# A change to a kernel

A Trainium2 kernel in raw Bass. Each change is traced through the code before it is run; then its result is given, and at the end why.

## The inputs

From the reference program:

~~~python
kernel_name = 'mk_cond_resid_d2_seqx_r2_30b40a'
~~~

The reference program's inputs, by name, type and shape:

~~~text
x: float32 [8, 512, 512]
fside_16xSxS_0: float32 [16, 512, 512]
cond_64: float32 [8, 64]
mask_BxS_bk0: bool [8, 512]
L0_cond_g_in: float32 [512]
L0_cond_null_attn_bias: float32 [16]
L0_cond_Wq: float32 [512, 1024]
L0_cond_Wkv: float32 [512, 128]
L0_cond_Wo: float32 [1024, 512]
L0_cond_g_out: float32 [512]
L1_cond_wt: float32 [8, 512]
L1_cond_wg: float32 [8, 64]
L1_cond_w_gate: float32 [8, 512, 256]
L1_cond_w_up: float32 [8, 512, 256]
L1_cond_w_down: float32 [8, 256, 512]
L1_cond_sw_gate: float32 [512, 512]
L1_cond_sw_up: float32 [512, 512]
L1_cond_sw_down: float32 [512, 512]
~~~

## The kernel

This version passes the check below. Parts that the changes do not touch are left out, as marked.

~~~python
import concourse.bass as bass
from concourse import mybir
from contextlib import ExitStack
F32 = mybir.dt.float32
F32R = mybir.dt.float32r
I32 = mybir.dt.int32
U8 = mybir.dt.uint8
U32 = mybir.dt.uint32
ALU = mybir.AluOpType
ACT = mybir.ActivationFunctionType
AX = mybir.AxisListType
P = 128
B, S, D = 8, 512, 512
H, DH = 16, 64
INNER = H * DH
TB = S // P
T = B * TB
DC = D // P
IC = INNER // P
E, M, TOPK = 8, 256, 2
SM = 2 * M
SC = SM // P
# ... lines 23 to 28 stand in the diff
MASKED = 2.0 ** 120
BANK = 512
# ... lines 31 to 36 left out
EARLY_B = 2
def build(nc, x, fside, cond, mask, g_in, null_bias, Wq, Wkv, Wo, g_out,
          wt, wg, w_gate, w_up, w_down, sw_gate, sw_up, sw_down, out):
    dram = {
        "q_hi": nc.dram_tensor("q_hi_d", (B, INNER, S), F32, kind="Internal").ap(),
        "q_lo": nc.dram_tensor("q_lo_d", (B, INNER, S), F32, kind="Internal").ap(),
        "k_hi": nc.dram_tensor("k_hi_d", (B, DH, S), F32, kind="Internal").ap(),
        "k_lo": nc.dram_tensor("k_lo_d", (B, DH, S), F32, kind="Internal").ap(),
        "mask": nc.dram_tensor("mask_d", (1, B * S), F32, kind="Internal").ap(),
        "oT": nc.dram_tensor("oT_d", (T, P, INNER), F32, kind="Internal").ap(),
        "x1": nc.dram_tensor("x1_d", (B * S, D), F32, kind="Internal").ap(),
        "w_hi": nc.dram_tensor("w_hi_d", (E, P, EW), F32, kind="Internal").ap(),
        "w_lo": nc.dram_tensor("w_lo_d", (E, P, EW), F32, kind="Internal").ap(),
        "ys": nc.dram_tensor("ys_d", (SLOT_TILES * P, D), F32, kind="Internal").ap(),
    }
    with ExitStack() as ctx:
        psum = ctx.enter_context(nc.psum_tensor("psum", [P, 8 * BANK], F32))
        ident = ctx.enter_context(nc.sbuf_tensor("ident", [P, P], F32))
        pow_half = ctx.enter_context(nc.sbuf_tensor("pow_half", [P, TB], F32))
        eps = ctx.enter_context(nc.sbuf_tensor("eps", [P, TB], F32))
        spare = {eng: ctx.enter_context(nc.sbuf_tensor(f"spare_{eng}", [1, TB], F32)) for eng in ("dve", "pool")}
        constants_set = ctx.enter_context(nc.semaphore("constants_set"))
        stage_constants(nc, ident, pow_half, eps, constants_set)
        logits = ctx.enter_context(nc.sbuf_tensor("logits", [P, T, E], F32))
        route = {
            "weights": ctx.enter_context(nc.sbuf_tensor("top_weights", [P, TOPK, T], F32)),
            "slots": ctx.enter_context(nc.sbuf_tensor("slots", [P, TOPK, T], I32)),
            "tokens": ctx.enter_context(nc.sbuf_tensor("slot_tokens", [P, SLOT_TILES], I32)),
            "experts": ctx.enter_context(nc.sbuf_tensor("tile_experts", [1, SLOT_TILES], I32)),
            "ends": ctx.enter_context(nc.sbuf_tensor("expert_ends", [1, E], I32)),
        }
        wo_x1 = ctx.enter_context(nc.sbuf_tensor("wo_x1", [P, IC * D], F32))
        wo_stage = wo_x1[:].rearrange("p (c n) -> p c n", c=IC)
        x1 = [wo_x1[:, i * TB * D:(i + 1) * TB * D].rearrange("p (t d) -> p t d", t=TB) for i in range(2)]
        x1_loaded = [ctx.enter_context(nc.semaphore(f"x1_loaded{i}")) for i in range(2)]
# ... lines 72 to 80 left out
        shared = {half: [ctx.enter_context(nc.sbuf_tensor(f"shared_{half}{n}", [P, DC, SM], F32R)) for n in range(3)]
                  for half in ("hi", "lo")}
        stage_output(nc, x, cond, wo_stage, wo_loaded, g_out, wt, wg, sw_gate, sw_up, sw_down, shared, dram, psum,
                     ident, pow_half, eps, spare, logits, x1, x1_loaded)
        partial = ctx.enter_context(nc.sbuf_tensor("partial", [P, EARLY_B * TB, D], F32))
# ... lines 86 to 97 stand in the diff
        eng.dma_start(experts[:, at + n * EW:at + (n + 1) * EW].bitcast(F32), dram[half][e]
                      ).then_inc(experts_loaded[e % PLACES], 16)
def bank(psum, i):
    return psum[:, i * BANK:(i + 1) * BANK]
# ... lines 102 to 104 left out
def stage_constants(nc, ident, pow_half, eps, constants_set):
    with nc.Block() as block:
        @block.gpsimd
        def _(pool):
            pool.memset(ident[:], 0.0).then_inc(constants_set, 1)
# ... lines 110 to 114 left out
def stage_project(nc, x, fside, cond, mask, g_in, null_bias, Wq, Wkv, dram, psum, resident, wo_x1, ident, pow_half,
                  eps, spare, values, null_value):
    with ExitStack() as ctx:
        def sb(name, shape, dt=F32):
            return ctx.enter_context(nc.sbuf_tensor(name, shape, dt))
        def sem(name):
            return ctx.enter_context(nc.semaphore(name))
# ... lines 122 to 429 left out
def stage_attend(nc, cond, w_gate, w_up, w_down, dram, psum, resident, ident, spare, values, Wo, wo_stage,
                 wo_loaded):
    RING, LEAD = 8, 7
    with ExitStack() as ctx:
        def sb(name, shape, dt=F32):
            return ctx.enter_context(nc.sbuf_tensor(name, shape, dt))
        def sem(name):
            return ctx.enter_context(nc.semaphore(name))
# ... lines 438 to 730 left out
def stage_output(nc, x, cond, wo_stage, wo_loaded, g_out, wt, wg, sw_gate, sw_up, sw_down, shared, dram, psum, ident,
                 pow_half, eps, spare, logits, x1_in, x1_loaded):
    with ExitStack() as ctx:
        def sb(name, shape, dt=F32):
            return ctx.enter_context(nc.sbuf_tensor(name, shape, dt))
        def sem(name):
            return ctx.enter_context(nc.semaphore(name))
# ... lines 738 to 746 left out
        x1 = [sb(f"x1_{i}", [P, D]) for i in range(2)]
# ... lines 748 to 782 left out
        def known(t):
            return isinstance(t, int)
# ... lines 785 to 833 left out
            def step(t, k, m):
                pool.wait_ge(ln_moments, t + 1)
                pool.tensor_tensor(out=rstd[:, k:k + 1], in0=moments[:, k, 1:2], in1=eps[:, 0:1], op=ALU.add
                                   ).then_inc(ln_shifted, 1)
                pool.wait_ge(ln_shifted, t + 1)
                pool.tensor_tensor(out=rstd[:, k:k + 1], in0=rstd[:, k:k + 1], in1=pow_half[:, 0:1], op=ALU.pow
                                   ).then_inc(ln_rstd, 1)
                pool.wait_ge(y_ready, t + 1)
                pool.tensor_tensor(out=x1[k][:], in0=x1[k][:], in1=g_rows[:], op=ALU.mult).then_inc(y_scaled, 1)
                pool.wait_ge(y_scaled, t + 1)
                pool.wait_ge(x_loaded[k], 16 * m + 16)
                pool.tensor_tensor(out=x1[k][:], in0=x1[k][:], in1=x_in[k][:], op=ALU.add).then_inc(x1_ready, 1)
# ... lines 846 to 900 left out
            def step(t, k, m):
                if not (known(t) and t + 1 >= T):
                    split_high(t + 1, 1 - k, m + k)
                if not (known(t) and t == 0):
                    copy_x1T(t - 1)
                if known(t) and t in SPLIT_AT:
                    n = SPLIT_AT[t]
                    act.wait_ge(shared_loaded[n], 16)
                    act.activation(shared["hi"][n][:], w_stage[n % 2][:], ACT.Copy).then_inc(shared_hi_ready, 1)
# ... lines 910 to 916 left out
        def _(pe):
# ... lines 918 to 946 left out
            def step(t, k, m):
                if not (known(t) and t < 2):
                    route(t - 2)
                project(t, k)
                if not (known(t) and t == 0):
                    transpose_x1(t - 1, 1 - k)
                if known(t) and t == 1:
                    group_logits()
            steps(pe, step)
# ... lines 956 to 962 stand in the diff
        def sem(name):
            return ctx.enter_context(nc.semaphore(name))
        NTE = [P, T, E]
        PAIRS = TOPK * T
        HOT = 8
        GROUPS = PAIRS // HOT
        expert_no, row_no, tile_no = sb("expert_no", [P, E]), sb("row_no", [P, P]), sb("tile_no", [P, SLOT_TILES])
        filled, token_no = sb("filled_at", [P, T]), sb("token_no", [P, TOPK * T])
        before, ones = sb("before", [P, P]), sb("ones", [P, P])
        first, second, taken, both = sb("first", NTE), sb("second", NTE), sb("taken", NTE), sb("both", NTE)
        work, shifted, totals = sb("work", NTE), sb("shifted", NTE), sb("totals", NTE)
        runs = [sb(f"runs{i}", NTE) for i in range(2)]
# ... lines 975 to 982 left out
        slot_tile, slot_row = sb("slot_tile", [P, TOPK * T]), sb("slot_row", [P, TOPK * T])
        row_hot = [sb(f"row_hot{i}", [P, HOT, P], F32R) for i in range(2)]
        tile_hot = [sb(f"tile_hot{i}", [P, HOT, SLOT_TILES], F32R) for i in range(2)]
        in_tile = [sb(f"in_tile{i}", [P, HOT, SLOT_TILES]) for i in range(2)]
        iotas, step, both_ready = sem("iotas"), sem("routing_step"), sem("both_ready")
        shifted_ready, exps_ready = sem("shifted_ready"), sem("exps_ready")
        counts_full, hot_used = sem("counts_full"), sem("hot_used")
        slots_split, row_hot_ready, in_tile_ready, tile_hot_ready = (sem("slots_split"), sem("row_hot_ready"),
                                                                     sem("in_tile_ready"), sem("tile_hot_ready"))
# ... lines 992 to 998 stand in the diff
        xT_lo = [room[:, (2 * i + 1) * DC * S:(2 * i + 2) * DC * S].rearrange("p (c n) -> p c n", c=DC) for i in range(2)]
        h_hi = room[:, 4 * DC * S:4 * DC * S + SC * S].rearrange("p (c n) -> p c n", c=SC)
        h_lo = room[:, 4 * DC * S + SC * S:4 * DC * S + 2 * SC * S].rearrange("p (c n) -> p c n", c=SC)
        leak = [sb(f"leak4_{i}", [P, S]) for i in range(2)]
# ... lines 1003 to 1005 left out
        y_bank, count_bank = [bank(psum, k) for k in (5, 6)], bank(psum, 7)
        pre_bank, total_bank, token_bank = count_bank[:, 0:T * E], count_bank[:, T * E:2 * T * E], count_bank[:, 0:SLOT_TILES]
# ... lines 1008 to 1016 left out
        def _(pool):
# ... lines 1018 to 1024 left out
            for out, pattern, channel in ((filled, [[P, T]], 0), (tile_no, [[1, SLOT_TILES]], 0),
                                          (row_no, [[1, P]], 0), (token_no, [[0, TOPK], [P, T]], 1)):
                pool.iota(out[:], pattern=pattern, base=0, channel_multiplier=channel,
# ... lines 1028 to 1040 stand in the diff
                act.wait_ge(xT_full, DC * b + c + 1)
                act.activation(xT_hi[b][:, c, :], x_bank(b, c), ACT.Copy).then_inc(xT_hi_ready, 1)
            for c in range(DC):
                split_x_high(0, c)
            for b in range(EARLY_B):
                for j in range(SC):
                    act.wait_ge(up_full, SC * b + j + 1)
                    if SC * b + j >= 2:
                        act.wait_ge(h_lo_ready, SC * b + j - 1)
                    act.activation(leak[j % 2][:], gate_bank[j % 2], ACT.Copy, scale=LEAK).then_inc(leak_ready, 1)
                    act.wait_ge(hidden_ready, SC * b + j + 1)
                    if b and j == 0:
                        act.wait_ge(y_full, TB * b)
# ... lines 1054 to 1059 stand in the diff
                    act.activation(score[:, 1, :], gap[:], ACT.Exp, scale=0.5).then_inc(exps_ready, 1)
        @block.vector
        def _(dve):
            done = [0]
            def then(instruction):
                done[0] += 1
                instruction.then_inc(step, 1)
                dve.wait_ge(step, done[0])
# ... lines 1068 to 1090 left out
            def scan_counts():
                dve.wait_ge(iotas, 9)
                dve.wait_ge(counts_full, 1)
                dve.tensor_copy(totals[:], grid(total_bank))
                then(dve.tensor_copy(runs[0][:], grid(total_bank)))
                src, far = 0, 1
                while far < T:
                    dve.tensor_copy(runs[1 - src][:, 0:far, :], runs[src][:, 0:far, :]).then_inc(step, 1)
                    done[0] += 1
                    then(dve.tensor_tensor(out=runs[1 - src][:, far:T, :], in0=runs[src][:, far:T, :],
# ... lines 1101 to 1107 stand in the diff
                then(dve.tensor_copy(ends[0][:], tiles[:]))
                end, far = 0, 1
                while far < E:
                    dve.tensor_copy(ends[1 - end][:, 0:far], ends[end][:, 0:far]).then_inc(step, 1)
# ... lines 1112 to 1114 left out
                    end, far = 1 - end, 2 * far
                return end
            def own_tiles(end):
# ... lines 1118 to 1130 left out
                then(dve.tensor_tensor(out=route["experts"][:], in0=owner[0:1, :], in1=tile_expert[:], op=ALU.add))
            def place_pairs(src, end):
# ... lines 1133 to 1140 left out
                then(dve.tensor_copy(route["slots"][:], slot_f[:]))
# ... lines 1142 to 1146 left out
                dve.tensor_copy(slot_tile[:], slot_part[:, 0, :]).then_inc(slots_split, 1)
                dve.tensor_copy(slot_row[:], slot_part[:, 1, :]).then_inc(slots_split, 1)
                dve.wait_ge(slots_split, 2)
            def weigh_pairs():
                dve.wait_ge(exps_ready, 2)
                then(dve.tensor_reduce(out=exp_sum[:], in_=exps[:], axis=AX.X, op=ALU.add))
                then(dve.reciprocal(score[:, 0, :], exp_sum[:]))
                then(dve.tensor_tensor(out=score[:, 1, :], in0=score[:, 1, :], in1=score[:, 0, :], op=ALU.mult))
                then(dve.tensor_tensor(out=norm[:], in0=score[:, 0, :], in1=score[:, 1, :], op=ALU.add))
                then(dve.tensor_scalar(out=norm[:], in0=norm[:], scalar1=TINY, scalar2=None, op0=ALU.add))
# ... lines 1157 to 1168 stand in the diff
                                  in1=slot_row[:, HOT * g:HOT * (g + 1)].unsqueeze(2).to_broadcast([P, HOT, P]),
                                  op=ALU.is_equal).then_inc(row_hot_ready, 1)
            def split_x_low(b, c):
                dve.wait_ge(xT_hi_ready, DC * b + c + 1)
                dve.tensor_tensor(out=xT_lo[b][:, c, :], in0=x_bank(b, c), in1=xT_hi[b][:, c, :].bitcast(F32),
                                  op=ALU.subtract).then_inc(xT_lo_ready, 1)
            def hide(b, j):
                n = SC * b + j + 1
                dve.wait_ge(leak_ready, n)
                dve.tensor_tensor(out=leak[j % 2][:], in0=gate_bank[j % 2], in1=leak[j % 2][:], op=ALU.max
                                  ).then_inc(leaky_ready, 1)
                dve.wait_ge(leaky_ready, n)
                dve.tensor_tensor(out=hidden[j % 2][:], in0=up_bank[j % 2], in1=leak[j % 2][:], op=ALU.mult
                                  ).then_inc(hidden_ready, 1)
# ... lines 1183 to 1192 stand in the diff
            choose_second()
# ... lines 1194 to 1230 stand in the diff
                pe.wait_ge(x1_loaded[b], 16)
                if b or c >= 2:
# ... lines 1233 to 1240 left out
            def gate_up(b, j):
                if SC * b + j >= 2:
                    pe.wait_ge(hidden_ready, SC * b + j - 1)
# ... lines 1244 to 1246 left out
                        done = three(dst[j % 2], hi[:, c, cols], lo[:, c, cols], xT_hi[b][:, c, :], xT_lo[b][:, c, :],
                                     c == 0, c == DC - 1)
# ... lines 1249 to 1255 stand in the diff
                                 j == 0, j == SC - 1)
                done.then_inc(y_full, 1)
            def count_pairs():
                pe.wait_ge(both_ready, 1)
                pe.wait_ge(iotas, 4)
                flat = both[:].rearrange("p t e -> p (t e)")
                pe.matmul(pre_bank, before[:], flat, start=True, stop=True)
                pe.matmul(total_bank, ones[:], flat, start=True, stop=True).then_inc(counts_full, 1)
            def find_tokens(g):
                pe.wait_ge(row_hot_ready, g + 1)
                pe.wait_ge(tile_hot_ready, g + 1)
                for n in range(HOT):
                    done = pe.matmul(token_bank, row_hot[g % 2][:, n, :], tile_hot[g % 2][:, n, :],
                                     start=(HOT * g + n == 0), stop=(HOT * g + n == PAIRS - 1))
                done.then_inc(hot_used, 1)
            for c in range(DC):
                transpose_x(0, c)
            pe.wait_ge(xT_lo_ready, DC)
            for j in range(SC):
                gate_up(0, j)
                transpose_x(1, j)
                if j == 1:
                    count_pairs()
            pe.wait_ge(h_lo_ready, SC)
            for t in range(TB):
                down(0, t)
            pe.wait_ge(xT_lo_ready, 2 * DC)
# ... lines 1283 to 1306 stand in the diff
        hidden = [sb(f"hidden{i}", [P, M]) for i in range(2)]
# ... lines 1308 to 1315 stand in the diff
        hT_full, hT_hi_ready, hT_lo_ready = sem("hT_full"), sem("hT_hi_ready"), sem("hT_lo_ready")
        y_full, y_copied = sem("y_full"), sem("y_copied")
# ... lines 1318 to 1332 stand in the diff
            return not (known(s) and s + 1 >= N)
        def has_last(s):
            return not (known(s) and s == 0)
        def from_third(s):
            return not (known(s) and s < 2)
        block = ctx.enter_context(nc.Block())
        @block.gpsimd
        def _(pool):
# ... lines 1341 to 1352 stand in the diff
            def make_ready(e):
                sp.wait_ge(experts_loaded[e % PLACES], 32 * (e // PLACES + 1))
                sp.sem_inc(experts_ready, 1)
# ... lines 1356 to 1359 left out
            for e in range(E - 2):
                if e + PLACES < E:
                    end = sp.value_load(route["ends"][0:1, e:e + 1], min_val=1, max_val=SLOT_TILES)
                    sp.wait_ge(y_full, end)
# ... lines 1364 to 1368 left out
        def _(act):
# ... lines 1370 to 1374 left out
            def round_hT(s, k):
                act.wait_ge(hT_full, s + 1)
                if from_third(s):
                    act.wait_ge(y_full, s - 1)
                act.activation(hT_hi[k][:].rearrange("p c n -> p (c n)"), hT_bank[k][:, 0:M], ACT.Copy
                               ).then_inc(hT_hi_ready, 1)
# ... lines 1381 to 1385 left out
            def store_y(s, k, m):
                act.wait_ge(y_full, s + 1)
                act.wait_ge(ys_stored[k], 16 * m)
                act.activation(y_out[k][:], y_bank[k], ACT.Copy).then_inc(y_copied, 1)
                act.wait_ge(y_copied, s + 1)
                act.dma_start(dram["ys"][bass.ds(s * P, P), :], y_out[k][:]).then_inc(ys_stored[k], 16)
            def step(s, k, m):
                if has_last(s):
                    round_hT(s - 1, 1 - k)
                if has_next(s):
                    round_xT(s + 1, 1 - k)
                leak_gate(s, k)
                if has_last(s):
# ... lines 1399 to 1408 stand in the diff
                dve.wait_ge(xT_hi_ready, s + 1)
                dve.tensor_tensor(out=xT_lo[k][:].rearrange("p c n -> p (c n)"), in0=xT_bank[k],
                                  in1=xT_hi[k][:].rearrange("p c n -> p (c n)").bitcast(F32), op=ALU.subtract
                                  ).then_inc(xT_lo_ready, 1)
            def lower_hT(s, k):
                dve.wait_ge(hT_hi_ready, s + 1)
                dve.tensor_tensor(out=hT_lo[k][:].rearrange("p c n -> p (c n)"), in0=hT_bank[k][:, 0:M],
                                  in1=hT_hi[k][:].rearrange("p c n -> p (c n)").bitcast(F32), op=ALU.subtract
                                  ).then_inc(hT_lo_ready, 1)
            def step(s, k, m):
# ... lines 1419 to 1427 left out
                    dve.wait_ge(hT_full, s - 1)
                dve.tensor_tensor(out=hidden[k][:], in0=up_bank[k][:, M:2 * M], in1=leak[k][:], op=ALU.mult
# ... lines 1430 to 1436 stand in the diff
                packed = pe.value_load(route["experts"][0:1, bass.ds(s, 1)], min_val=0,
                                     max_val=(PLACES - 1) * 2 * EW * E + E - 1)
                return packed % E, pe.snap(packed // E)
            def transpose_x(s, k, m):
                pe.wait_ge(xg_loaded[k], 16 * m + 16)
# ... lines 1442 to 1454 left out
            def transpose_h(s, k):
                pe.wait_ge(hidden_ready, s + 1)
                if from_third(s):
                    pe.wait_ge(hT_lo_ready, s - 1)
                for c in range(MC):
                    last = pe.transpose(hT_bank[k][:, c * P:(c + 1) * P], hidden[k][:, c * P:(c + 1) * P], ident[:])
                last.then_inc(hT_full, 1)
            def down(s, k):
                at = expert_and_place(s)[1]
                pe.wait_ge(hT_lo_ready, s + 1)
                if from_third(s):
                    pe.wait_ge(y_copied, s - 1)
                for c in range(MC):
                    last = three(y_bank[k], hT_hi[k][:, c, :], hT_lo[k][:, c, :], at + (DC + c) * D, c == 0, c == MC - 1)
                last.then_inc(y_full, 1)
            def step(s, k, m):
                e, at = expert_and_place(s)
                pe.wait_ge(experts_ready, e + 1)
# ... lines 1473 to 1480 left out
                gate_up(s, k, range(DC // 2, DC), at).then_inc(up_full, 1)
                if has_last(s):
# ... lines 1483 to 1490 stand in the diff
            return ctx.enter_context(nc.sbuf_tensor(name, shape, dt))
        def sem(name):
            return ctx.enter_context(nc.semaphore(name))
# ... lines 1494 to 1496 left out
        total = [sb(f"total{i}", [P, D])[:] for i in range(2)]
# ... lines 1498 to 1500 left out
        rows = [sb(f"picked_rows{i}", [P, TOPK], I32) for i in range(2)]
# ... lines 1502 to 1504 left out
        h_hi_ready, h_lo_ready, y_full = sem("h_hi_ready"), sem("h_lo_ready"), sem("y6_full")
        rows_ready = sem("picked_rows_ready")
        picked_loaded = [sem(f"picked_loaded{i}") for i in range(2)]
        y_added, first_added, total_ready = sem("y_added"), sem("first_added"), sem("total_ready")
        out_stored = [sem(f"out_stored{i}") for i in range(2)]
        out_rows = out.rearrange("b s d -> (b s) d")
        xT_bank, gate_bank = [bank(psum, k) for k in (0, 1)], [bank(psum, k) for k in (2, 3)]
# ... lines 1512 to 1523 stand in the diff
            return known(u) and u == 0
        def last(u):
            return known(u) and u == LAST
# ... lines 1527 to 1566 stand in the diff
                if not (known(u) and u < 2):
                    act.wait_ge(up_full, SC * u - SC)
                for c in range(DC):
                    act.wait_ge(xT_full, DC * u + c + 1)
                    act.activation(xT_hi[k][:, c, :], xT_bank[c % 2], ACT.Copy).then_inc(xT_hi_ready, 1)
            def step(u, k, m):
                for j in range(SC):
                    act.wait_ge(up_full, SC * u + j + 1)
                    if not (first(u) and j < 2):
                        act.wait_ge(h_lo_ready, SC * u + j - 1)
                    act.activation(leak[j % 2], gate_bank[j % 2], ACT.Copy, scale=LEAK).then_inc(leak_ready, 1)
                    act.wait_ge(hidden_ready, SC * u + j + 1)
                    if j == 0 and not first(u):
                        act.wait_ge(y_full, TB * u)
                    act.activation(h_hi[:, j, :], hidden[j % 2], ACT.Copy).then_inc(h_hi_ready, 1)
# ... lines 1582 to 1588 stand in the diff
                for c in chunks:
# ... lines 1590 to 1603 stand in the diff
                    dve.tensor_tensor(out=leak[j % 2], in0=gate_bank[j % 2], in1=leak[j % 2], op=ALU.max
                                      ).then_inc(leaky_ready, 1)
                    dve.wait_ge(leaky_ready, SC * u + j + 1)
                    dve.tensor_tensor(out=hidden[j % 2], in0=up_bank[j % 2], in1=leak[j % 2], op=ALU.mult
                                      ).then_inc(hidden_ready, 1)
# ... lines 1609 to 1631 stand in the diff
                pe.wait_ge(x1_loaded[k], 16 * m + 16)
                for c in chunks:
                    if not (first(u) and c < 2):
# ... lines 1635 to 1642 left out
            def down(t, js):
                rows = slice(t * P, (t + 1) * P)
                for j in js:
                    done = three(y_bank[t % 2], h_hi[:, j, rows], h_lo[:, j, rows], down_hi[:, j, :], down_lo[:, j, :],
                                 j == 0, j == SC - 1)
                return done
            def step(u, k, m):
# ... lines 1650 to 1661 left out
                pe.wait_ge(h_lo_ready, SC * u + SC - 1)
                for t in range(2):
                    if not first(u):
                        pe.wait_ge(y_added, TB * u + t - 1)
                    down(t, range(0, SC - 1))
                pe.wait_ge(h_lo_ready, SC * u + SC)
                for t in range(2):
                    down(t, range(SC - 1, SC)).then_inc(y_full, 1)
                if not last(u):
                    transpose_x(u + 1, 1 - k, m + k, range(2, DC))
                for t in range(2, TB):
# ... lines 1673 to 1679 stand in the diff
def kernel(**inputs):
    import numpy as np
# ... lines 1682 to 1693 left out
~~~

## The check

Each version is built for the chip and then run in the instruction-level simulator with its race detector on. The run must end, and the outputs must be finite and agree with the reference within bounds. A version can fail by a data race, a semaphore race, a deadlock, NaN or inf, wrong values, a read of memory that it has not written, or a refusal by the build. The simulator fills memory that was never written with NaN and refuses most reads of bytes that still belong to an earlier tile.

## Change 1, to the kernel above

~~~diff
--- before.py
+++ after.py
@@ -23,6 +23,7 @@
 MC = M // P
 G = 64
 SLOT_TILES = T * TOPK + E
+USED_TILES = SLOT_TILES - 1
 EPS = 1e-5
 TINY = 1e-20
 LEAK = 0.01
@@ -86,12 +87,25 @@
         with ExitStack() as held:
             experts = held.enter_context(nc.sbuf_tensor("expert_weights", [P, PLACES * 2 * EW], F32R))
             experts_loaded = [held.enter_context(nc.semaphore(f"experts_loaded{i}")) for i in range(PLACES)]
-            stage_route(nc, dram, psum, ident, logits, shared, route, experts, experts_loaded, x1, x1_loaded, partial)
-            stage_experts(nc, dram, psum, ident, spare, experts, experts_loaded, route, x1, x1_loaded)
+            rows = [held.enter_context(nc.sbuf_tensor(f"slot_rows{i}", [P, 1], I32)) for i in range(2)]
+            xg = [held.enter_context(nc.sbuf_tensor(f"xg{i}", [P, D], F32)) for i in range(2)]
+            rows_ready = held.enter_context(nc.semaphore("rows_ready"))
+            xg_loaded = [held.enter_context(nc.semaphore(f"xg_loaded{i}")) for i in range(2)]
+            stage_route(nc, dram, psum, ident, logits, shared, route, experts, experts_loaded, x1, x1_loaded, partial,
+                        spare, rows, xg, rows_ready, xg_loaded)
+            stage_experts(nc, dram, psum, ident, spare, experts, experts_loaded, route, x1, x1_loaded, rows, xg,
+                          rows_ready, xg_loaded)
         stage_shared(nc, dram, psum, ident, spare, shared, route, x1, x1_loaded, partial, out)
 def load_x1(eng, dram, x1, b, k, x1_loaded):
     eng.dma_start(x1[k][:], dram["x1"][bass.ds(b * S, S), :].rearrange("(t p) d -> p t d", p=P)
                   ).then_inc(x1_loaded[k], 16)
+def gather_rows(pool, dram, route, ident, spare, s, k, rows, xg, rows_ready, xg_loaded):
+    pool.tensor_copy(rows[k][:], route["tokens"][:, bass.ds(s, 1)]).then_inc(rows_ready, 1)
+    pool.wait_ge(rows_ready, s + 1)
+    pool.tensor_tensor(out=spare["pool"][:, 0:1], in0=ident[0:1, 0:1], in1=ident[0:1, 0:1], op=ALU.mult)
+    pool.indirect_dma_start(out=xg[k][:], out_offset=None, in_=dram["x1"],
+                            in_offset=bass.IndirectOffsetOnAxis(ap=rows[k][:].bitcast(U32), axis=0)
+                            ).then_inc(xg_loaded[k], 16)
 def load_expert(eng, dram, experts, e, experts_loaded):
     at = e % PLACES * 2 * EW
     for n, half in enumerate(("w_hi", "w_lo")):
@@ -956,7 +970,8 @@
             route(T - 2)
             transpose_x1(T - 1, 1)
             route(T - 1)
-def stage_route(nc, dram, psum, ident, logits, shared, route, experts, experts_loaded, x1, x1_loaded, partial):
+def stage_route(nc, dram, psum, ident, logits, shared, route, experts, experts_loaded, x1, x1_loaded, partial, spare, rows,
+                xg, rows_ready, xg_loaded):
     with ExitStack() as ctx:
         def sb(name, shape, dt=F32):
             return ctx.enter_context(nc.sbuf_tensor(name, shape, dt))
@@ -992,7 +1007,9 @@
         xT_full, xT_hi_ready, xT_lo_ready = sem("xT4_full"), sem("xT4_hi_ready"), sem("xT4_lo_ready")
         up_full, leak_ready, leaky_ready, hidden_ready = (sem("up4_full"), sem("leak4_ready"), sem("leaky4_ready"),
                                                           sem("hidden4_ready"))
-        h_hi_ready, h_lo_ready, y_full, y_added = sem("h4_hi_ready"), sem("h4_lo_ready"), sem("y4_full"), sem("y4_added")
+        h_hi_ready, h_lo_ready, y_full, y_copied = (sem("h4_hi_ready"), sem("h4_lo_ready"), sem("y4_full"),
+                                                    sem("y4_copied"))
+        tokens_ready, x_added = sem("tokens_ready"), sem("x4_added")
         at = 2 * EW
         room = experts[:, at:at + 4 * EW]
         xT_hi = [room[:, (2 * i) * DC * S:(2 * i + 1) * DC * S].rearrange("p (c n) -> p c n", c=DC) for i in range(2)]
@@ -1028,13 +1045,30 @@
                           allow_small_or_imprecise_dtypes=True).then_inc(iotas, 1)
             pool.wait_ge(iotas, 8)
             pool.memset(filled[:, 0:1], -1.0).then_inc(iotas, 1)
-            for g in range(GROUPS):
+            def tile_hots(g):
+                pool.wait_ge(slots_split, 1)
+                pool.tensor_tensor(out=in_tile[g % 2][:], in0=tile_no[:].unsqueeze(1).to_broadcast([P, HOT, SLOT_TILES]),
+                                   in1=slot_tile[:, HOT * g:HOT * (g + 1)].unsqueeze(2).to_broadcast([P, HOT, SLOT_TILES]),
+                                   op=ALU.is_equal).then_inc(in_tile_ready, 1)
                 pool.wait_ge(in_tile_ready, g + 1)
                 if g >= 2:
                     pool.wait_ge(hot_used, g - 1)
                 pool.tensor_tensor(out=tile_hot[g % 2][:], in0=in_tile[g % 2][:],
                                    in1=token_no[:, HOT * g:HOT * (g + 1)].unsqueeze(2).to_broadcast([P, HOT, SLOT_TILES]),
                                    op=ALU.mult).then_inc(tile_hot_ready, 1)
+            def add_x(b, t):
+                pool.wait_ge(y_copied, TB * b + t + 1)
+                pool.tensor_tensor(out=partial[:, TB * b + t, :], in0=partial[:, TB * b + t, :], in1=x1[b][:, t, :], op=ALU.add
+                                   ).then_inc(x_added, 1)
+            for t in range(TB):
+                add_x(0, t)
+            for g in range(GROUPS):
+                tile_hots(g)
+            pool.wait_ge(tokens_ready, 1)
+            for s in range(2):
+                gather_rows(pool, dram, route, ident, spare, s, s, rows, xg, rows_ready, xg_loaded)
+            for t in range(TB):
+                add_x(1, t)
         @block.scalar
         def _(act):
             def split_x_high(b, c):
@@ -1054,6 +1088,9 @@
                     act.activation(h_hi[:, j, :], hidden[j % 2][:], ACT.Copy).then_inc(h_hi_ready, 1)
                     if b + 1 < EARLY_B:
                         split_x_high(b + 1, j)
+                for t in range(TB):
+                    act.wait_ge(y_full, TB * b + t + 1)
+                    act.activation(partial[:, TB * b + t, :], y_bank[t % 2], ACT.Copy).then_inc(y_copied, 1)
                 if b == 0:
                     act.wait_ge(shifted_ready, 2)
                     act.activation(exps[:], shifted[:], ACT.Exp, scale=0.5).then_inc(exps_ready, 1)
@@ -1101,7 +1138,7 @@
                                            in1=runs[src][:, 0:T - far, :], op=ALU.add))
                     src, far = 1 - src, 2 * far
                 return src
-            def count_tiles():
+            def count_tiles(src):
                 then(dve.tensor_tensor(out=more[:], in0=runs[src][:, T - 1, :].unsqueeze(2).to_broadcast([P, E, T]),
                                        in1=filled[:].unsqueeze(1).to_broadcast([P, E, T]), op=ALU.is_gt))
                 then(dve.tensor_reduce(out=tiles[:], in_=more[:], axis=AX.X, op=ALU.add))
@@ -1157,12 +1194,7 @@
                 then(dve.reciprocal(exp_sum[:], norm[:]))
                 then(dve.tensor_tensor(out=route["weights"][:], in0=score[:],
                                        in1=exp_sum[:].unsqueeze(1).to_broadcast([P, TOPK, T]), op=ALU.mult))
-            def one_hot(g):
-                if g >= 2:
-                    dve.wait_ge(tile_hot_ready, g - 1)
-                dve.tensor_tensor(out=in_tile[g % 2][:], in0=tile_no[:].unsqueeze(1).to_broadcast([P, HOT, SLOT_TILES]),
-                                  in1=slot_tile[:, HOT * g:HOT * (g + 1)].unsqueeze(2).to_broadcast([P, HOT, SLOT_TILES]),
-                                  op=ALU.is_equal).then_inc(in_tile_ready, 1)
+            def row_hots(g):
                 if g >= 2:
                     dve.wait_ge(hot_used, g - 1)
                 dve.tensor_tensor(out=row_hot[g % 2][:], in0=row_no[:].unsqueeze(1).to_broadcast([P, HOT, P]),
@@ -1183,10 +1215,6 @@
                 dve.wait_ge(h_hi_ready, n)
                 dve.tensor_tensor(out=h_lo[:, j, :], in0=hidden[j % 2][:], in1=h_hi[:, j, :].bitcast(F32),
                                   op=ALU.subtract).then_inc(h_lo_ready, 1)
-            def add_x(b, t):
-                dve.wait_ge(y_full, TB * b + t + 1)
-                dve.tensor_tensor(out=partial[:, TB * b + t, :], in0=y_bank[t % 2], in1=x1[b][:, t, :], op=ALU.add
-                                  ).then_inc(y_added, 1)
             choose_first()
             for c in range(DC):
                 split_x_low(0, c)
@@ -1194,37 +1222,29 @@
             for j in range(2):
                 hide(0, j)
                 split_x_low(1, j)
+            src = scan_counts()
             hide(0, 2)
             split_x_low(1, 2)
-            src = scan_counts()
+            end = count_tiles(src)
             hide(0, 3)
             split_x_low(1, 3)
-            end = count_tiles()
-            add_x(0, 0)
             own_tiles(end)
-            add_x(0, 1)
-            add_x(0, 2)
             place_pairs(src, end)
-            add_x(0, 3)
-            one_hot(0)
+            row_hots(0)
+            row_hots(1)
             hide(1, 0)
-            one_hot(1)
+            row_hots(2)
+            row_hots(3)
             hide(1, 1)
-            one_hot(2)
+            row_hots(4)
+            row_hots(5)
             hide(1, 2)
-            one_hot(3)
+            row_hots(6)
+            row_hots(7)
             hide(1, 3)
+            dve.wait_ge(hot_used, GROUPS)
+            dve.tensor_copy(route["tokens"][:], token_bank).then_inc(tokens_ready, 1)
             weigh_pairs()
-            add_x(1, 0)
-            one_hot(4)
-            add_x(1, 1)
-            one_hot(5)
-            add_x(1, 2)
-            one_hot(6)
-            add_x(1, 3)
-            one_hot(7)
-            dve.wait_ge(hot_used, GROUPS)
-            then(dve.tensor_copy(route["tokens"][:], token_bank))
         @block.tensor
         def _(pe):
             def transpose_x(b, c):
@@ -1249,7 +1269,7 @@
                 done.then_inc(up_full, 1)
             def down(b, t):
                 if TB * b + t >= 2:
-                    pe.wait_ge(y_added, TB * b + t - 1)
+                    pe.wait_ge(y_copied, TB * b + t - 1)
                 tokens = slice(t * P, (t + 1) * P)
                 for j in range(SC):
                     done = three(y_bank[t % 2], h_hi[:, j, tokens], h_lo[:, j, tokens], down_hi[:, j, :], down_lo[:, j, :],
@@ -1283,24 +1303,20 @@
             for j in range(SC):
                 gate_up(1, j)
                 if j:
-                    find_tokens(j - 1)
+                    find_tokens(2 * j - 2)
+                    find_tokens(2 * j - 1)
+            find_tokens(6)
+            find_tokens(7)
             pe.wait_ge(h_lo_ready, 2 * SC)
-            down(1, 0)
-            down(1, 1)
-            find_tokens(3)
-            down(1, 2)
-            find_tokens(4)
-            down(1, 3)
-            for g in range(5, GROUPS):
-                find_tokens(g)
-def stage_experts(nc, dram, psum, ident, spare, experts, experts_loaded, route, x1, x1_loaded):
+            for t in range(TB):
+                down(1, t)
+def stage_experts(nc, dram, psum, ident, spare, experts, experts_loaded, route, x1, x1_loaded, rows, xg, rows_ready,
+                  xg_loaded):
     with ExitStack() as ctx:
         def sb(name, shape, dt=F32):
             return ctx.enter_context(nc.sbuf_tensor(name, shape, dt))
         def sem(name):
             return ctx.enter_context(nc.semaphore(name))
-        rows = [sb(f"slot_rows{i}", [P, 1], I32) for i in range(2)]
-        xg = [sb(f"xg{i}", [P, D]) for i in range(2)]
         xT_hi = [sb(f"xT5_hi{i}", [P, DC, P], F32R) for i in range(2)]
         xT_lo = [sb(f"xT5_lo{i}", [P, DC, P], F32R) for i in range(2)]
         leak = [sb(f"leak{i}", [P, M]) for i in range(2)]
@@ -1308,8 +1324,7 @@
         hT_hi = [sb(f"hT_hi{i}", [P, MC, P], F32R) for i in range(2)]
         hT_lo = [sb(f"hT_lo{i}", [P, MC, P], F32R) for i in range(2)]
         y_out = [sb(f"y_out{i}", [P, D]) for i in range(2)]
-        experts_ready, rows_ready = sem("experts_ready"), sem("rows_ready")
-        xg_loaded = [sem(f"xg_loaded{i}") for i in range(2)]
+        experts_ready = sem("experts_ready")
         xT_full, xT_hi_ready, xT_lo_ready = sem("xT5_full"), sem("xT5_hi_ready"), sem("xT5_lo_ready")
         up_full = sem("gate_up_full")
         leak_ready, leaky_ready, hidden_ready = sem("leak_ready"), sem("leaky_ready"), sem("hidden_ready")
@@ -1318,15 +1333,14 @@
         ys_stored = [sem(f"ys_stored{i}") for i in range(2)]
         xT_bank, up_bank = [bank(psum, k) for k in (0, 1)], [bank(psum, k) for k in (2, 3)]
         hT_bank, y_bank = [bank(psum, k) for k in (4, 5)], [bank(psum, k) for k in (6, 7)]
-        N = SLOT_TILES
+        N = USED_TILES
         def steps(eng, step):
             for s in range(4):
                 step(s, s % 2, s // 2)
-            with eng.Fori(2, N // 2 - 1) as m:
+            with eng.Fori(2, N // 2) as m:
                 for k in range(2):
                     step(2 * m + k, k, m)
-            step(N - 2, 0, N // 2 - 1)
-            step(N - 1, 1, N // 2 - 1)
+            step(N - 1, 0, N // 2)
         def known(s):
             return isinstance(s, int)
         def has_next(s):
@@ -1341,12 +1355,7 @@
             def step(s, k, m):
                 if from_third(s):
                     pool.wait_ge(xT_full, s - 1)
-                pool.tensor_copy(rows[k][:], route["tokens"][:, bass.ds(s, 1)]).then_inc(rows_ready, 1)
-                pool.wait_ge(rows_ready, s + 1)
-                pool.tensor_tensor(out=spare["pool"][:, 0:1], in0=ident[0:1, 0:1], in1=ident[0:1, 0:1], op=ALU.mult)
-                pool.indirect_dma_start(out=xg[k][:], out_offset=None, in_=dram["x1"],
-                                        in_offset=bass.IndirectOffsetOnAxis(ap=rows[k][:].bitcast(U32), axis=0)
-                                        ).then_inc(xg_loaded[k], 16)
+                    gather_rows(pool, dram, route, ident, spare, s, k, rows, xg, rows_ready, xg_loaded)
             steps(pool, step)
         @block.sync
         def _(sp):
@@ -1399,10 +1408,10 @@
                     store_y(s - 1, 1 - k, m + k - 1)
             round_xT(0, 0)
             steps(act, step)
-            round_hT(N - 1, 1)
-            store_y(N - 1, 1, N // 2 - 1)
+            round_hT(N - 1, 0)
+            store_y(N - 1, 0, N // 2)
             for k in range(2):
-                act.wait_ge(ys_stored[k], 16 * N // 2)
+                act.wait_ge(ys_stored[k], 16 * ((N + 1 - k) // 2))
         @block.vector
         def _(dve):
             def lower_xT(s, k):
@@ -1430,7 +1439,7 @@
                                   ).then_inc(hidden_ready, 1)
             lower_xT(0, 0)
             steps(dve, step)
-            lower_hT(N - 1, 1)
+            lower_hT(N - 1, 0)
         @block.tensor
         def _(pe):
             def expert_and_place(s):
@@ -1483,8 +1492,8 @@
                     down(s - 1, 1 - k)
             transpose_x(0, 0, 0)
             steps(pe, step)
-            transpose_h(N - 1, 1)
-            down(N - 1, 1)
+            transpose_h(N - 1, 0)
+            down(N - 1, 0)
 def stage_shared(nc, dram, psum, ident, spare, shared, route, x1, x1_loaded, partial, out):
     with ExitStack() as ctx:
         def sb(name, shape, dt=F32):
@@ -1512,12 +1521,12 @@
         up_bank, y_bank = [bank(psum, k) for k in (4, 5)], [bank(psum, k) for k in (6, 7)]
         (gate_hi, up_hi, down_hi), (gate_lo, up_lo, down_lo) = shared["hi"], shared["lo"]
         LAST = B - EARLY_B - 1
-        def batches(eng, step):
-            step(0, 0, EARLY_B // 2)
-            with eng.Fori(0, LAST // 2) as g:
-                step(2 * g + 1, 1, g + EARLY_B // 2)
-                step(2 * g + 2, 0, g + EARLY_B // 2 + 1)
-            step(LAST, 1, (B - 1) // 2)
+        def batches(step):
+            for u in range(LAST + 1):
+                step(u, u % 2, (u + EARLY_B) // 2)
+        TILES = [TB * b + t for u in range(LAST + 1) for b in ([u] if u < EARLY_B else []) + [u + EARLY_B]
+                 for t in range(TB)]
+        place = TILES.index
         def known(u):
             return isinstance(u, int)
         def first(u):
@@ -1527,40 +1536,37 @@
         block = ctx.enter_context(nc.Block())
         @block.sync
         def _(sp):
+            def store(b, t, rows):
+                sp.wait_ge(total_ready, place(TB * b + t) + 1)
+                sp.dma_start(out_rows[b * S + t * P:b * S + (t + 1) * P, :], rows).then_inc(out_stored[t % 2], 16)
             def step(u, k, m):
+                if u < EARLY_B:
+                    for t in range(TB):
+                        store(u, t, partial[:, TB * u + t, :])
                 b = u + EARLY_B
                 for t in range(TB):
-                    sp.wait_ge(total_ready, TB * b + t + 1)
-                    sp.dma_start(out_rows[bass.ds(b * S + t * P, P), :], total[t % 2]).then_inc(out_stored[t % 2], 16)
+                    store(b, t, total[t % 2])
                 if u + 2 <= LAST:
                     load_x1(sp, dram, x1, b + 2, k, x1_loaded)
-            for q in range(EARLY_B * TB):
-                sp.wait_ge(total_ready, q + 1)
-                sp.dma_start(out_rows[q * P:(q + 1) * P, :], partial[:, q, :]).then_inc(out_stored[q % 2], 16)
-            for u in range(LAST + 1):
-                step(u, u % 2, (u + EARLY_B) // 2)
+            batches(step)
             for k in range(2):
                 sp.wait_ge(out_stored[k], 16 * T // 2)
         @block.gpsimd
         def _(pool):
-            def gather(q, n):
-                if not (known(q) and q < 2):
-                    pool.wait_ge(total_ready, q - 1)
-                pool.tensor_copy(rows[n][:], route["slots"][:, :, bass.ds(q, 1)].rearrange("p k a -> p (k a)")
+            def gather(q):
+                n, seen = q % 2, place(q)
+                if seen >= 2:
+                    pool.wait_ge(total_ready, seen - 1)
+                pool.tensor_copy(rows[n][:], route["slots"][:, :, q:q + 1].rearrange("p k a -> p (k a)")
                                  ).then_inc(rows_ready, 1)
-                pool.wait_ge(rows_ready, q + 1)
-                pool.tensor_tensor(out=spare["pool"][:, 0:1], in0=ident[0:1, 0:1], in1=ident[0:1, 0:1], op=ALU.mult)
+                pool.wait_ge(rows_ready, seen + 1)
                 for j in range(TOPK):
                     pool.indirect_dma_start(out=picked[n][j], out_offset=None, in_=dram["ys"],
                                             in_offset=bass.IndirectOffsetOnAxis(ap=rows[n][:, j:j + 1].bitcast(U32),
                                                                                 axis=0)
                                             ).then_inc(picked_loaded[n], 16)
-            def step(u, k, m):
-                for t in range(TB):
-                    gather(TB * (u + EARLY_B) + t, t % 2)
-            for q in range(EARLY_B * TB):
-                gather(q, q % 2)
-            batches(pool, step)
+            for q in TILES:
+                gather(q)
         @block.scalar
         def _(act):
             def split_x_high(u, k):
@@ -1582,7 +1588,7 @@
                 if not last(u):
                     split_x_high(u + 1, 1 - k)
             split_x_high(0, 0)
-            batches(act, step)
+            batches(step)
         @block.vector
         def _(dve):
             def split_x_low(u, k, chunks):
@@ -1590,14 +1596,15 @@
                     dve.wait_ge(xT_hi_ready, DC * u + c + 1)
                     dve.tensor_tensor(out=xT_lo[k][:, c, :], in0=xT_bank[c % 2], in1=xT_hi[k][:, c, :].bitcast(F32),
                                       op=ALU.subtract).then_inc(xT_lo_ready, 1)
-            def add_picked(acc, n, q, h):
-                dve.wait_ge(picked_loaded[n], 16 * TOPK * (h + 1))
+            def add_picked(acc, q):
+                n = q % 2
+                dve.wait_ge(picked_loaded[n], 16 * TOPK * (place(q) // 2 + 1))
                 for j, added in enumerate((first_added, total_ready)):
                     dve.scalar_tensor_tensor(out=acc, in0=picked[n][j],
-                                             scalar=route["weights"][:, j, bass.ds(q, 1)], in1=acc,
+                                             scalar=route["weights"][:, j, q:q + 1], in1=acc,
                                              op0=ALU.mult, op1=ALU.add).then_inc(added, 1)
                     if j == 0:
-                        dve.wait_ge(first_added, q + 1)
+                        dve.wait_ge(first_added, place(q) + 1)
             def step(u, k, m):
                 for j in range(SC):
                     dve.wait_ge(leak_ready, SC * u + j + 1)
@@ -1609,23 +1616,22 @@
                     dve.wait_ge(h_hi_ready, SC * u + j + 1)
                     dve.tensor_tensor(out=h_lo[:, j, :], in0=hidden[j % 2], in1=h_hi[:, j, :].bitcast(F32),
                                       op=ALU.subtract).then_inc(h_lo_ready, 1)
-                    if first(u) and j < SC - 1:
-                        for q in range(3 * j, min(3 * j + 3, EARLY_B * TB)):
-                            add_picked(partial[:, q, :], q % 2, q, q // 2)
+                    if u < EARLY_B:
+                        add_picked(partial[:, TB * u + j, :], TB * u + j)
                 for t in range(TB):
                     if t % 2 == 0 and not last(u):
                         split_x_low(u + 1, 1 - k, range(t, t + 2))
                     n = t % 2
                     q = TB * (u + EARLY_B) + t
-                    h = TB // 2 * (u + EARLY_B) + t // 2
                     done = TB * u + t + 1
                     dve.wait_ge(y_full, done)
-                    dve.wait_ge(out_stored[n], 16 * h)
+                    if place(q) >= 2:
+                        dve.wait_ge(out_stored[n], 16 * (place(q) // 2))
                     dve.tensor_tensor(out=total[n], in0=y_bank[n], in1=x1[k][:, t, :], op=ALU.add).then_inc(y_added, 1)
                     dve.wait_ge(y_added, done)
-                    add_picked(total[n], n, q, h)
+                    add_picked(total[n], q)
             split_x_low(0, 0, range(DC))
-            batches(dve, step)
+            batches(step)
         @block.tensor
         def _(pe):
             def transpose_x(u, k, m, chunks):
@@ -1673,7 +1679,7 @@
                     pe.wait_ge(y_added, TB * u + t - 1)
                     down(t, range(0, SC)).then_inc(y_full, 1)
             transpose_x(0, 0, EARLY_B // 2, range(DC))
-            batches(pe, step)
+            batches(step)
 _INS = ['x', 'fside_16xSxS_0', 'cond_64', 'mask_BxS_bk0', 'L0_cond_g_in', 'L0_cond_null_attn_bias', 'L0_cond_Wq',
         'L0_cond_Wkv', 'L0_cond_Wo', 'L0_cond_g_out', 'L1_cond_wt', 'L1_cond_wg', 'L1_cond_w_gate', 'L1_cond_w_up',
         'L1_cond_w_down', 'L1_cond_sw_gate', 'L1_cond_sw_up', 'L1_cond_sw_down']
~~~

### Trace

1. Hunks in order.
 - `USED_TILES = SLOT_TILES - 1`, so 71 against 72.
 - `rows`, `xg`, `rows_ready`, `xg_loaded` move into `held`, and `gather_rows` becomes a helper.
 - stage_route: `y_added` is replaced by `y_copied`, `tokens_ready` and `x_added`. Pool takes the tile one-hots, the x additions and gathers 0 and 1. ACT evacuates banks 5 and 6 into `partial`. `count_tiles` takes `src`, and the DVE and PE orders change.
 - stage_experts: N=71, with new loop bounds and tails, and gathers only from the third tile.
 - stage_shared: `batches` is unrolled, tile order follows `TILES`/`place`, the partial stores are interleaved, and the pool filler op is dropped.

2. Tile count. T=32, TOPK=2, P=128, E=8. There are 8192 pairs, so the sum of ceilings is at most (8192+8*127)/128 = 71.9, hence 71. Can a picked row lie in tile 71 of `ys`, which is now unwritten? No: used tiles are 0..70. `sp.wait_ge(y_full, end)` asks at most 71, and `y_full` reaches 71.

3. Loop. `steps` gives 0..3, then m=2..34 gives 4..69, then `step(N - 1, 0, N // 2)` is s=70=2*35. `has_next(70)` is false. `store_y(70, 0, 35)` waits `ys_stored[0]` >= 560, its 35 earlier stores. The final waits are 16*36 for k=0 and 16*35 for k=1, matching 36 even and 35 odd tiles. The tails `round_hT`, `lower_hT`, `transpose_h` and `down` all use slot 0.

4. Gathers across the stages. In stage_route s=0,1 raise `rows_ready` to 2 and each `xg_loaded[k]` to 16. Later, s=2 passes `pool.wait_ge(xT_full, s - 1)` at 1, copies, and waits for `rows_ready` 3. Slot 0 of `xg` is free because tile 0 is transposed, and `rows[0]` because its DMA has landed. PE waits `16*m+16`: 16, then 32. The semaphores live in `held`, so counts carry over. Is `tokens` written before the early read? `tokens_ready` is raised by the copy out of `token_bank`, which follows `hot_used` >= 8.

5. Stage_route on DVE. `scan_counts` now precedes `hide(0, 2)`. It needs `counts_full`, from PE after `gate_up(0,1)` and `transpose_x(1,1)`. Neither printed wait names hide(0,2), since gate_up waits on `hidden_ready` only from j=2. The inner waits of `transpose_x` are left out; splits (1,0) and (1,1) are already issued. `iotas` reaches 9 before Pool's first new wait. No cycle shows.

6. PE batch 1. gate_up(1,1) waits hidden 4, then find 0 and 1 need row_hots 0 and 1, which precede hide(1,0). gate_up(1,2) waits hidden 5; hide(1,0) needs leak 5, which ACT issues after four y copies and the exps. Those copies need down(0,0..3); down(0,2) waits `y_copied` 1 and down(0,3) waits 2. row_hots(2) and (3) need `hot_used` 1 and 2, from find 0 and 1.
 - gate_up(1,3) needs hide(1,1), behind row_hots(3).
 - row_hots(4) and (5) need 3 and 4, from find 2 and 3 after gate_up(1,2).
 - row_hots(6) and (7) need 5 and 6, from find 4 and 5 after gate_up(1,3); hide(1,2) before them needs up 7, already issued. Then find 6 and 7, and hide(1,3) needs up 8.
 The chain ends.

7. Pool batch 0 and one-hots. `add_x(0,t)` waits `y_copied` 1..4, available before batch 1's leak. `tile_hots(g)` then waits `hot_used` g-1, at most 6 for g=7, issued as above. Is `slots_split` >= 1 enough for `slot_tile`? Its copy is the first of the two increments, and the Trainium skill's page "PSUM — Partial Sum Buffer" gives VectorE's queue as strict FIFO, so value 1 means `slot_tile`. Pool reads only that one.

8. `in_tile[g % 2]` is overwritten at g after the multiply g-2 read it. Pool waited `in_tile_ready` g in trip g-1, and that compare was issued behind multiply g-2. The Trainium skill's page "GPSIMD Engine Reference" says a core starts the next instruction after finishing its own share, and each core keeps its partitions. The compare completing on all cores therefore puts the old read behind it. The RAW from compare to multiply has `pool.wait_ge(in_tile_ready, g + 1)`. `tile_hot` reuse has `hot_used`. Pool touches only SBUF here, including `partial` and `x1`; PSUM is read by ACT, as that engine may.

9. Banks. down at index i waits `y_copied` i-1, the copy of i-2 in the same bank. find_tokens(0) overwrites the `pre_bank` columns only after `row_hot_ready` 1, behind place_pairs. The token copy waits for all eight groups. `x1[b]` is loaded: `y_copied` follows `y_full`, which follows PE's `x1_loaded[b]` wait. `h_hi` reuse keeps `act.wait_ge(y_full, TB * b)`.

10. End of the stage. The last `add_x(1,3)` raises `x_added`, which no printed line waits on, while `x1[1]` is reloaded and `partial` is read in later stages. Order rests on the end of `nc.Block()`, whose workings the printed lines do not show. The other stages also hand memory over at that boundary.

11. Space. Stage_route gains two `xg` of 2048 B and two 4 B rows, about 4.1 KiB. The visible sum, with PLACES taken as 3 (`room` of 4*EW is exactly 12288 elements), is near 200,000 B against about 212,800. Lines 975 to 982 are left out, so the total cannot be formed.

12. Stage_shared. `TILES` is 0-3, 8-11, 4-7, 12-15, 16-31; parity is kept since groups are four long. Tile 8 has place 4: gather waits total 3, rows 5; DVE waits picked 16*2*3=96, and `out_stored[0]` 32, the stores at places 0 and 2. Tile 4 has place 8: picked 160. Tile 31: picked 512, stored 240. SP follows the same order, so `total_ready` place+1 names the right tile. Final 256 per semaphore is met. x1 reloads follow the four total stores, with m=(u+2)//2 giving 1,1,2,2,3,3.

13. Dropped filler op. It wrote only `spare`; `pool.wait_ge(rows_ready, seen + 1)` still precedes both indirect DMAs. `picked[n]` and `rows[n]` are released by `total_ready` seen-1. The skill does not say why a filler would be needed.

14. Weighing. No certain or possible fault follows from printed lines. The riskiest new access is Pool's in-place addition on `partial`, closed on the read side by `pool.wait_ge(y_copied, TB * b + t + 1)`. Residual doubt lies in the block end, the space in hidden lines, and Pool's acceptance of `is_equal`. The forecast is a pass.

Verdict before the run: it passes the check (chance of passing: 80 in 100).

### Result

The version was refused by the build.

~~~text
AssertionError: tensor_tensor on nc.gpsimd: is_equal with in0 dt.float32, in1 dt.float32 and out dt.float32 has no Pool-engine datapath: with a floating-point out the Pool engine runs only pow, or add, subtract and mult on floating-point inputs (neuron-cc: NCC_IBIR766 "the Pool engine only supports pow/add/subtract/mult for float TensorTensor", or NCC_IXCG966 / NCC_IXCG083 when in0 is a 32- or 64-bit integer); use nc.vector.tensor_tensor
  line 94, in build: stage_route(nc, dram, psum, ident, logits, shared, route, experts, experts_loaded, x1, x1_loaded, partial,
  line 1033, in stage_route: @block.gpsimd
  line 1066, in _: tile_hots(g)
  line 1050, in tile_hots: pool.tensor_tensor(out=in_tile[g % 2][:], in0=tile_no[:].unsqueeze(1).to_broadcast([P, HOT, SLOT_TILES]),
~~~

## Why change 1 failed

Another version passed the same check. Against the failing version (the hunks that bear on the fault; 2 others are left out):

~~~diff
--- before.py
+++ after.py
@@ -1046,10 +1046,6 @@
             pool.wait_ge(iotas, 8)
             pool.memset(filled[:, 0:1], -1.0).then_inc(iotas, 1)
             def tile_hots(g):
-                pool.wait_ge(slots_split, 1)
-                pool.tensor_tensor(out=in_tile[g % 2][:], in0=tile_no[:].unsqueeze(1).to_broadcast([P, HOT, SLOT_TILES]),
-                                   in1=slot_tile[:, HOT * g:HOT * (g + 1)].unsqueeze(2).to_broadcast([P, HOT, SLOT_TILES]),
-                                   op=ALU.is_equal).then_inc(in_tile_ready, 1)
                 pool.wait_ge(in_tile_ready, g + 1)
                 if g >= 2:
                     pool.wait_ge(hot_used, g - 1)
@@ -1194,12 +1190,17 @@
                 then(dve.reciprocal(exp_sum[:], norm[:]))
                 then(dve.tensor_tensor(out=route["weights"][:], in0=score[:],
                                        in1=exp_sum[:].unsqueeze(1).to_broadcast([P, TOPK, T]), op=ALU.mult))
-            def row_hots(g):
+            def one_hots(g):
                 if g >= 2:
                     dve.wait_ge(hot_used, g - 1)
                 dve.tensor_tensor(out=row_hot[g % 2][:], in0=row_no[:].unsqueeze(1).to_broadcast([P, HOT, P]),
                                   in1=slot_row[:, HOT * g:HOT * (g + 1)].unsqueeze(2).to_broadcast([P, HOT, P]),
                                   op=ALU.is_equal).then_inc(row_hot_ready, 1)
+                if g >= 2:
+                    dve.wait_ge(tile_hot_ready, g - 1)
+                dve.tensor_tensor(out=in_tile[g % 2][:], in0=tile_no[:].unsqueeze(1).to_broadcast([P, HOT, SLOT_TILES]),
+                                  in1=slot_tile[:, HOT * g:HOT * (g + 1)].unsqueeze(2).to_broadcast([P, HOT, SLOT_TILES]),
+                                  op=ALU.is_equal).then_inc(in_tile_ready, 1)
             def split_x_low(b, c):
                 dve.wait_ge(xT_hi_ready, DC * b + c + 1)
                 dve.tensor_tensor(out=xT_lo[b][:, c, :], in0=x_bank(b, c), in1=xT_hi[b][:, c, :].bitcast(F32),
@@ -1219,28 +1220,29 @@
             for c in range(DC):
                 split_x_low(0, c)
             choose_second()
-            for j in range(2):
-                hide(0, j)
-                split_x_low(1, j)
+            hide(0, 0)
+            split_x_low(1, 0)
             src = scan_counts()
+            hide(0, 1)
+            split_x_low(1, 1)
+            end = count_tiles(src)
             hide(0, 2)
             split_x_low(1, 2)
-            end = count_tiles(src)
+            own_tiles(end)
             hide(0, 3)
             split_x_low(1, 3)
-            own_tiles(end)
             place_pairs(src, end)
-            row_hots(0)
-            row_hots(1)
+            one_hots(0)
+            one_hots(1)
             hide(1, 0)
-            row_hots(2)
-            row_hots(3)
+            one_hots(2)
+            one_hots(3)
             hide(1, 1)
-            row_hots(4)
-            row_hots(5)
+            one_hots(4)
+            one_hots(5)
             hide(1, 2)
-            row_hots(6)
-            row_hots(7)
+            one_hots(6)
+            one_hots(7)
             hide(1, 3)
             dve.wait_ge(hot_used, GROUPS)
             dve.tensor_copy(route["tokens"][:], token_bank).then_inc(tokens_ready, 1)
~~~

The refused call is the first `tensor_tensor` in the new `tile_hots(g)`, behind its `pool.wait_ge(slots_split, 1)`: `pool.tensor_tensor(out=in_tile[g % 2][:], in0=tile_no[:]..., in1=slot_tile[:, ...]..., op=ALU.is_equal)`. `tile_no`, `slot_tile` and `in_tile` all come from `sb(name, shape, dt=F32)` without another dtype, so both inputs and the output are float32. The deciding rule comes from the message: with a floating-point output, Pool runs only pow, or add, subtract and mult on floating-point inputs. `is_equal` is none of these. Tracing stops at the call `tile_hots(g)`; no instruction ran.

Before the change the same comparison was `dve.tensor_tensor` in `one_hot`. Only the multiply by `token_no` was on Pool, and `ALU.mult` is allowed. The other Pool arithmetic that the change adds, the addition in `add_x`, is allowed too.

The repair deletes the comparison and its `pool.wait_ge(slots_split, 1)` from `tile_hots`. It puts the comparison back on Vector in `one_hots`, with `dve.wait_ge(tile_hot_ready, g - 1)` restored for reuse of `in_tile`, and the calls are renamed to match. This cures the fault, since the operation now has an engine that performs it. The other reorderings in the call-list hunk do not bear on the refusal.

On a chip. The build refuses this version, so no program exists and nothing reaches a chip.

The trace in hindsight. Steps 7 and 8 were incomplete. They followed the moved comparison's waits, core shares and buffer reuse, and nothing in the result contradicts that. On legality, step 8 checked only the memory: "Pool touches only SBUF here". The operation itself was never tested. Step 14 is a false step: it called the in-place addition on `partial` the riskiest new access and found no possible fault in the printed lines, although the refused comparison is printed. It named "Pool's acceptance of `is_equal`" as residual doubt and still forecast a pass, so the right place was reached but left open.

The diff showed the warning: `op=ALU.is_equal` moved from `dve.tensor_tensor` to `pool.tensor_tensor`, on tiles that default to `F32`. The printed Pool `tensor_tensor` calls of the passing kernel use only add, pow and mult; its printed `is_equal` calls are on Vector. The exact rule had to come from knowledge of the builder.

The counts in steps 2, 3, 6 and 12 hold on recounting: 71 tiles, last slot 0, and final store counts of 576, 560 and 256. The ordering argument for `slots_split` at 1 was not run, and the passing version no longer contains that wait.

To carry over. When a change moves a `tensor_tensor` from Vector to Pool, check the ALU operation together with the input and output dtypes, as well as memory and waits: with a floating-point output, by the builder's message, a comparison such as `is_equal` is refused there.
